# A change to a kernel

A Trainium2 kernel in raw Bass. Each change is traced through the code before it is run; then its result is given, and at the end why.

## The inputs

From the reference program:

~~~python
kernel_name = 'mk_adaln_d1_jaxref_r8_339c1e'
~~~

The reference program's inputs, by name, type and shape:

~~~text
L0_attn_x: float32 [4, 1024, 128]
L0_attn_Wq: float32 [128, 128]
L0_attn_Wk: float32 [128, 128]
L0_attn_Wv: float32 [128, 128]
L0_attn_Wf: float32 [16, 128]
L0_attn_Wg1: float32 [8, 128]
L0_attn_Wg2: float32 [128, 8]
L0_attn_ln_w: float32 [128]
L0_attn_Wo: float32 [128, 128]
L0_ffn_Wg: float32 [128, 8]
L0_ffn_bg: float32 [8]
L0_ffn_W1: float32 [8, 128, 512]
L0_ffn_b1: float32 [8, 512]
L0_ffn_W2: float32 [8, 512, 128]
L0_ffn_b2: float32 [8, 128]
L0_ffn_gamma: float32 [128]
L0_ffn_beta: float32 [128]
L0_c: float32 [4, 128]
L0_wmod: float32 [128, 768]
~~~

## The kernel

This version passes the check below. Parts that the changes do not touch are left out, as marked.

~~~python
from contextlib import ExitStack
import concourse.bass as bass
from concourse import mybir
F32 = mybir.dt.float32
BF16 = mybir.dt.bfloat16
I32 = mybir.dt.int32
ALU = mybir.AluOpType
ACT = mybir.ActivationFunctionType
AX = mybir.AxisListType.X
P = 128
B, N, D = 4, 1024, 128
H, HD = 16, 8
E, F = 8, 512
NT = N // P
U = NT * B
W = B * P
C = 32
NC = P // C
G = 4
HG = H // G
FC = F // P
TOK = 3 * P + H
NB = 2 * B * N // P + E
LOG_ZERO = -30000.0
EPS_LN, EPS_GATE, EPS_NORM = 1e-5, 1e-8, 1e-12
PAD = 1 << 20
ROWS = B * N
EW = F + FC + D
CONST_WIDTHS = [("ident", P), ("later", P), ("upto", P), ("before", P), ("ones", P), ("headsel", P),
# ... lines 30 to 35 left out
CONST_N = _at
def wait(eng, sem, value):
    if not (isinstance(value, int) and value <= 0):
        eng.wait_ge(sem, value)
def build(nc, x, wq_t, wk_t, wkv_t, wf_t, wg1, wg2_t, lnw, wo_t, wg, bg, w1, b1_t, w2, b2, gamma, beta, c_t, wmod,
          consts, out):
    ctx = ExitStack()
    with ctx:
        def sb(name, shape, dt=F32):
            return ctx.enter_context(nc.sbuf_tensor(name, shape, dt))
        def psum(name, shape, dt=F32):
            return ctx.enter_context(nc.psum_tensor(name, shape, dt))
        def sem(name):
            return ctx.enter_context(nc.semaphore(name))
        h2_rows = nc.dram_tensor("h2_rows", (ROWS, D), F32, kind="Internal").ap()
        y_rows = nc.dram_tensor("y_rows", (2 * ROWS, D), F32, kind="Internal").ap()
# ... lines 52 to 56 left out
        gz = sb("gz", [P, NT, B, P + H])
        wqs = sb("wqs", [P, P])
        wks = sb("wks", [P, P])
        wtok = sb("wtok", [P, TOK])
# ... lines 61 to 68 left out
        csil = sb("csil", [P, B])
        modT = sb("modT", [P, 2, B])
        mod = sb("mod", [P, 4, B, P])
        gam = sb("gam", [P, 2, P])
        epst = sb("epst", [P, 2])
# ... lines 74 to 77 left out
        ln = sb("ln", [P, 8, U])
        mean = sb("mean", [P, U])
        rstd = sb("rstd", [P, U])
        zf = sb("zf", [P, U * H])
        rk = sb("rk", [P, U * H])
# ... lines 83 to 86 left out
        WORK = 38 * W
        work = sb("work", [P, WORK])
        def ws(at, n):
            return work[:, at:at + n]
# ... lines 91 to 94 left out
        cbc = ws(10 * W, B * P).rearrange("p (b w) -> p b w", b=B)
        cur = [0]
        def take(n):
            cur[0] += n
            return ws(cur[0] - n, n)
# ... lines 100 to 103 left out
        R, EM, PR = ([take(W), take(W)] for _ in range(3))
# ... lines 105 to 110 left out
        za = o1
# ... lines 112 to 115 left out
        UE = U * E
        base = 0
        def at(n):
            nonlocal base
            base += n
            return ws(base - n, n)
# ... lines 122 to 148 left out
        GB = [at(W) for _ in range(2)]
# ... lines 150 to 154 left out
        def o1v(j):
            return (xn2, onT, h2)[j].rearrange("p (b w) -> p b w", b=B)
        def DBG(n):
            return xs[:, n].rearrange("p (b d) -> p b d", b=B)
        CA = {k: ct[:, a:a + n] for k, (a, n) in CONST_AT.items()}
        ident = CA["ident"]
        ps4x = psum("ps4x", [P, 4, 512])
        ps = [psum(f"ps{i}", [P, 512]) for i in range(4)] + [ps4x[:, i] for i in range(4)]
# ... lines 163 to 176 left out
        def S(n):
            return s[n]
        block = ctx.enter_context(nc.Block())
        def cols(t, start, n):
            return t[:, start:start + n] if isinstance(start, int) else t[:, bass.ds(start, n)]
        def kv_step(n, lo):
            if isinstance(n, int):
                return kv[:, n, :, lo:lo + P]
            return kv[:, bass.ds(n, 1), :, lo:lo + P].rearrange("p a b w -> p (a b) w")
        def gate_step(n):
            if isinstance(n, int):
                return gz[:, n, :, 0:P]
            return gz[:, bass.ds(n, 1), :, 0:P].rearrange("p a b w -> p (a b) w")
# ... lines 190 to 193 left out
        def step_view(t, n):
            return t[:, bass.ds(n, 1)].rearrange("p a w -> p (a w)") if not isinstance(n, int) else t[:, n]
# ... lines 196 to 200 left out
            def store_h2(q):
                sp.wait_ge(S("h2_ready"), q + 1)
                dst = h2_v[q] if isinstance(q, int) else h2_v[bass.ds(q, 1)].rearrange("a p b d -> (a p) b d")
                sp.dma_start(dst, h2.rearrange("p (b d) -> p b d", b=B)).then_inc(S("h2_stored"), 16)
# ... lines 205 to 230 left out
        W_LOADS = 11
        @block.scalar
        def _(act):
            act.dma_start(cs[:, :], c_t).then_inc(S("c_in"), 16)
            act.dma_start(wmods[:, :], wmod).then_inc(S("c_in"), 16)
            for dst, src in ((ct[:, :], consts), (wqs[:, :], wq_t), (wks[:, :], wk_t), (wtok[:, 0:2 * P], wkv_t),
                             (wtok[:, 3 * P:TOK], wf_t), (wg1s[:, :], wg1), (wg2s[:, :], wg2_t), (wos[:, :], wo_t),
                             (lnws[:, :], lnw), (wgs[:, :], wg), (bgs[:, :], bg.partition_broadcast(P))):
                act.dma_start(dst, src).then_inc(S("w_in"), 16)
            act.wait_ge(S("c_in"), 32)
            nc.scalar.activation(csil[:, :], cs[:, :], ACT.Silu).then_inc(S("csil_ready"), 1)
            act.wait_ge(S("eps_ready"), 1)
            act.wait_ge(S("var_ready"), 1)
            nc.scalar.activation(ln[:, 5], ln[:, 4], ACT.Sqrt, bias=epst[:, 0:1], scale=1.0 / P).then_inc(S("std_ready"), 1)
            def a_step(n):
                act.wait_ge(S("q_done"), n + 1)
                nc.scalar.activation(step_view(qT, n), ps[2][:, :], ACT.Silu).then_inc(S("q_evac"), 1)
                act.wait_ge(S("k_done"), n + 1)
                nc.scalar.activation(step_view(kT, n), ps[3][:, :], ACT.Silu).then_inc(S("k_evac"), 1)
                for b in range(B):
                    act.wait_ge(S("tok_done"), n * B + b + 1)
                    dst = kv[:, bass.ds(n, 1), b].rearrange("p a w -> p (a w)") if not isinstance(n, int) else kv[:, n, b]
                    nc.scalar.activation(dst, ps[4 + b][:, 0:2 * P], ACT.Silu).then_inc(S("kv_evac"), 1)
            for n in range(2):
                a_step(n)
            with act.Fori(1, NT // 2) as i:
                for m in range(2):
                    a_step(i * 2 + m)
            act.wait_ge(S("gz_evac"), U)
            for j in range(4):
                v = gz[:, 2 * j:2 * j + 2, :, 0:P].rearrange("p a b w -> p (a b) w")
                last = nc.scalar.activation(v, v, ACT.Sigmoid)
            last.then_inc(S("gate_ready"), 1)
            act.wait_ge(S("kss_cl"), 1)
            nc.scalar.activation(rk[:, :], rk[:, :], ACT.Sqrt).then_inc(S("ksqrt"), 1)
            act.wait_ge(S("za_ready"), 1)
            nc.scalar.activation(za, za, ACT.Exp, scale=-1.0).then_inc(S("ez_ready"), 1)
            act.wait_ge(S("ez_ready"), 1)
            nc.scalar.activation(za, za, ACT.Ln, bias=1.0).then_inc(S("lz_ready"), 1)
            act.wait_ge(S("g_done"), 1)
            nc.scalar.activation(eg[:, :], ps[0][:, :], ACT.Exp).then_inc(S("eg_ready"), 1)
            act.wait_ge(S("f_done"), 1)
            for b in range(B):
                last = nc.scalar.activation(ef[:, :].rearrange("p (n g b s) -> p b n g s", n=NT, g=G, b=B)[:, b],
# ... lines 275 to 278 left out
            def decay(t, b):
                act.wait_ge(S("D_done"), t + 1)
                wait(act, S("P_ready"), t - 1)
                nc.scalar.activation(EM[b % 2], ps[b % 2][:, :], ACT.Exp).then_inc(S("E_ready"), 1)
            def spread_q(n):
                wait(act, S("A_done"), n * B)
                for h in range(HG):
                    last = nc.scalar.activation(Qx[:, h * W:(h + 1) * W], step_view(qT, n), ACT.Copy, scale=CA["head_of"][:, h:h + 1])
                last.then_inc(S("Qx_ready"), 1)
            def evacuate_on(q):
                act.wait_ge(S("T1_done"), q + 1)
                wait(act, S("router_done"), q - 1)
                nc.scalar.activation(onT, ps[2][:, :], ACT.Copy).then_inc(S("onT_ready"), 1)
            def evacuate_h2(q):
                act.wait_ge(S("T2_done"), q + 1)
                act.wait_ge(S("Wo_done"), min(q + 2, NT) if isinstance(q, int) else q + 2)
                if isinstance(q, int) and q > NT - 3:
                    act.wait_ge(S("router_done"), q)
                nc.scalar.activation(h2T, ps[2][:, :], ACT.Copy).then_inc(S("h2T_ready"), 1)
            def spread_values(r, m, cs):
                act.wait_ge(S("vp_ready"), r + 1)
                wait(act, S("PV_done"), (r - 1) * B)
                for c in cs:
                    nc.scalar.activation(vx[m].rearrange("p (bg c w) -> p bg c w", c=NC, w=C)[:, :, c], vp.rearrange("p (bg w) -> p bg w", w=C),
                                         ACT.Copy, scale=CA["chunk_of"][:, c:c + 1]).then_inc(S("vx_ready"), 1)
            def act_step(n, m, A=True, Ct=True, more=True):
                t = n * B
                decay(t + 1, 1)
                if Ct: evacuate_h2(n - 3)
                if more: spread_values(n + 1, 1 - m, range(0, 2))
                decay(t + 2, 2)
                if more: spread_values(n + 1, 1 - m, range(2, NC))
                decay(t + 3, 3)
                if more: decay(t + 4, 0)
                if A: evacuate_on(n - 1)
                if more: spread_q(n + 1)
            act.wait_ge(S("w_in"), 16 * W_LOADS)
            act.wait_ge(S("q_evac"), NT)
            spread_q(0)
            spread_values(0, 0, range(NC))
            decay(0, 0)
            act_step(0, 0, A=False, Ct=False)
            act_step(1, 1, Ct=False)
            act_step(2, 0, Ct=False)
            with act.Fori(1, NT // 2 - 1) as i:
                for m in range(2):
                    act_step(i * 2 + 1 + m, 1 - m)
            act_step(NT - 1, 1, more=False)
            evacuate_h2(NT - 3)
            evacuate_on(NT - 1)
            evacuate_h2(NT - 2)
            evacuate_h2(NT - 1)
# ... lines 331 to 334 left out
            def expert(i):
                return act.value_load(ebi[0:1, i:i + 1].bitcast(I32) if isinstance(i, int) else ebi[0:1, bass.ds(i, 1)].bitcast(I32), min_val=0, max_val=E - 1)
            def take_expert(i, m):
                e = expert(i)
                wait(act, S("y_ready"), i - 3)
                nc.scalar.activation(w1e[m], wtab[:, bass.ds(e * EW, EW)], ACT.Copy).then_inc(S("w1e_ready"), 1)
            def gelu(i, m):
                act.wait_ge(S("h1_ready"), i + 1)
                wait(act, S("mm2_done"), i - 1)
                nc.scalar.activation(ge[m], h1[m], ACT.Gelu).then_inc(S("gelu_ready"), 1)
# ... lines 345 to 355 left out
            def share(n, j, m):
                act.wait_ge(S(f"y_in{m}"), 32 * (j + 1))
                wait(act, S("x3_ready"), n - 3)
                for b in range(B):
                    last = nc.scalar.activation(ysum[m][:, b * P:(b + 1) * P], cols(Y1, (n * B + b) * P, P), ACT.Copy, scale=cols(tw1, n * B + b, 1))
                last.then_inc(S("c1"), 1)
# ... lines 362 to 367 left out
        def _(pe):
            pe.wait_ge(S("c_in"), 32)
            pe.wait_ge(S("csil_ready"), 1)
            for i in range(2):
                last = nc.tensor.matmul(ps[0][:, 4 * i:4 * i + 4], wmods[:, i * D:(i + 1) * D], csil[:, :], start=True, stop=True)
            last.then_inc(S("modt_done"), 1)
            pe.wait_ge(S("w_in"), 16 * W_LOADS)
            nc.tensor.matmul(ps[1][:, 0:P], wg1s[:, :], wg2s[:, :], start=True, stop=True).then_inc(S("wgate_done"), 1)
            pe.wait_ge(S("cbc_ready"), 1)
            for b in range(B):
                last = nc.tensor.matmul(ps[4 + b][:, :], cbc[:, b], wmods[:, 2 * D:6 * D], start=True, stop=True)
            last.then_inc(S("mod_done"), 1)
            def transposes(n, m):
                wait(pe, S("xn_ready"), n * B + B)
                wait(pe, S("hT_ready"), (n - 1) * B)
                for b in range(B):
                    last = nc.tensor.transpose(ps[m][:, b * P:(b + 1) * P], xn[m][:, b * P:(b + 1) * P], ident)
                last.then_inc(S("xT_done"), 1)
            def projections(n, m):
                wait(pe, S("hT_ready"), (n + 1) * B)
                wait(pe, S("q_evac"), n)
                nc.tensor.matmul(ps[2][:, :], wqs[:, :], hT[m], start=True, stop=True).then_inc(S("q_done"), 1)
                wait(pe, S("k_evac"), n)
                nc.tensor.matmul(ps[3][:, :], wks[:, :], hT[m], start=True, stop=True).then_inc(S("k_done"), 1)
                for b in range(B):
                    wait(pe, S("kv_evac"), (n - 1) * B + b + 1)
                    wait(pe, S("gz_evac"), (n - 1) * B + b + 1)
                    nc.tensor.matmul(ps[4 + b][:, 0:TOK], hT[m][:, b * P:(b + 1) * P], wtok[:, :], start=True, stop=True).then_inc(S("tok_done"), 1)
            pe.wait_ge(S("modt_evac"), 1)
            pe.wait_ge(S("wgate_evac"), 1)
            transposes(0, 0)
            transposes(1, 1)
            pe.wait_ge(S("mod_evac"), 1)
            projections(0, 0)
            with pe.Fori(1, NT // 2) as i:
# ... lines 403 to 407 left out
            pe.wait_ge(S("f_ready"), 1)
            pe.wait_ge(S("gz_evac"), U)
            pe.wait_ge(S("k_evac"), NT)
            nc.tensor.matmul(ps[0][:, :], CA["later"], zf[:, :], start=True, stop=True).then_inc(S("g_done"), 1)
# ... lines 412 to 417 left out
            def open_group(dst):
                nc.tensor.matmul(dst, onebf[:, :], onebf[:, 0:1], start=True, stop=True)
            def state_updates(n, m):
                pe.wait_ge(S("kd_ready"), n + 1)
                pe.wait_ge(S("vx_ready"), (n + 1) * B)
                wait(pe, S("o1_ready"), n)
                for b in range(B):
                    for g in range(G):
                        at = b * P + g * C
                        last = nc.tensor.matmul(rowbank[g * C:(g + 1) * C, 0, b * P:(b + 1) * P], kd[m][:, at:at + C],
                                                vx[m][:, b * W + g * P:b * W + (g + 1) * P], start=True, stop=True)
                last.then_inc(S("U_done"), 1)
            def log_decay(t, b):
                pe.wait_ge(S("R_ready"), t + 1)
                wait(pe, S("E_ready"), t - 1)
                nc.tensor.matmul(ps[b % 2][:, :], CA["later"], R[b % 2], start=True, stop=False)
                nc.tensor.matmul(ps[b % 2][:, :], far[:, :], acausal[:, :], start=False, stop=True).then_inc(S("D_done"), 1)
# ... lines 435 to 449 left out
            def weighted_values(t, n, m, b):
                pe.wait_ge(S("P_ready"), t + 1)
                wait(pe, S("om_ready"), t)
                for g in range(G):
                    last = nc.tensor.matmul(ps[3][:, g * P:(g + 1) * P], vx[m][:, b * W + g * P:b * W + (g + 1) * P], PR[b % 2][:, g * P:(g + 1) * P],
                                            start=True, stop=True)
                last.then_inc(S("PV_done"), 1)
# ... lines 457 to 467 left out
            def turn_on(q):
                pe.wait_ge(S("on_ready"), q + 1)
                wait(pe, S("logits_ready"), q - 1)
                for b in range(B):
                    last = nc.tensor.transpose(ps[2][:, b * P:(b + 1) * P], on[:, b * P:(b + 1) * P], ident)
                last.then_inc(S("T1_done"), 1)
            def output_projection(q):
                pe.wait_ge(S("onT_ready"), q + 1)
                for b in range(B):
                    last = nc.tensor.matmul(ps[2][:, b * P:(b + 1) * P], onT[:, b * P:(b + 1) * P], wog[:, b], start=True, stop=True)
                last.then_inc(S("Wo_done"), 1)
            def turn_h2(q):
                pe.wait_ge(S("h2_ready"), q + 1)
                pe.wait_ge(S("x2_ready"), min(q + 2, NT) if isinstance(q, int) else q + 2)
                if isinstance(q, int) and q > NT - 3:
                    pe.wait_ge(S("logits_ready"), q)
                for b in range(B):
                    last = nc.tensor.transpose(ps[2][:, b * P:(b + 1) * P], h2[:, b * P:(b + 1) * P], ident)
                last.then_inc(S("T2_done"), 1)
            def router(q):
                pe.wait_ge(S("h2T_ready"), q + 1)
                for b in range(B):
                    last = nc.tensor.matmul(ps[2][:, b * E:(b + 1) * E], h2T[:, b * P:(b + 1) * P], wgs[:, :], start=True, stop=True)
                last.then_inc(S("router_done"), 1)
# ... lines 492 to 517 left out
            pe.wait_ge(S("wog_ready"), B)
            pe.wait_ge(S("eps_ready"), 3)
            pe_step(0, 0, A=False, Ct=False)
            pe_step(1, 1, Ct=False)
# ... lines 522 to 536 left out
            nc.tensor.matmul(ps[0][:, 0:UE], CA["before"], M, start=True, stop=True).then_inc(S("rank_done"), 1)
            nc.tensor.matmul(ps[1][:, 0:UE], CA["ones"], M, start=True, stop=True).then_inc(S("rank_done"), 1)
            pe.wait_ge(S("logits_ready"), NT)
            def place(i, m, first=False, last=False):
                pe.wait_ge(S("onehot_ready"), i + 1)
                for k in range(4):
                    mm = nc.tensor.matmul(ps[2][:, 0:NB], oneS[m][:, k * P:(k + 1) * P], oneB[m][:, k * NB:(k + 1) * NB],
                                          start=first and k == 0, stop=last and k == 3)
                mm.then_inc(S("inv_done"), 1)
# ... lines 546 to 555 left out
            def expert(i):
                return pe.value_load(ebi[0:1, i:i + 1].bitcast(I32) if isinstance(i, int) else ebi[0:1, bass.ds(i, 1)].bitcast(I32), min_val=0, max_val=E - 1)
            def turn_rows(i, j, m4):
                m = m4 % 2
                pe.wait_ge(S(f"gath{m4}"), 16 * (j + 1))
                wait(pe, S("xT_ready"), i - 1)
                nc.tensor.transpose(ps[m][:, 0:P], xg[m4], ident).then_inc(S("Tx_done"), 1)
            def hidden(i, m, m4):
                pe.wait_ge(S("w1e_ready"), i + 1)
                pe.wait_ge(S("xT_ready"), i + 1)
                wait(pe, S("h1_ready"), i - 1)
                for c in range(FC):
                    last = nc.tensor.matmul(ps[2 + m][:, c * P:(c + 1) * P], w1e[m4][:, c * P:(c + 1) * P], xTe[m], start=True, stop=True)
                last.then_inc(S("mm1_done"), 1)
            def result(i, m, e):
                pe.wait_ge(S("gelu_ready"), i + 1)
                wait(pe, S("y_ready"), i - 1)
                for c in range(FC):
                    last = nc.tensor.matmul(ps[4 + m][:, 0:P], ge[m][:, c * P:(c + 1) * P], w2s[:, bass.ds(e * F + c * P, P)], start=(c == 0), stop=(c == FC - 1))
                last.then_inc(S("mm2_done"), 1)
            def pe_block(i, j, m):
                e = expert(i - 2)
                turn_rows(i, j, m)
                hidden(i - 1, (m - 1) % 2, (m - 1) % 4)
                result(i - 2, m % 2, e)
# ... lines 581 to 584 left out
            pe_block(3, 0, 3)
            with pe.Fori(1, NB // 4) as j:
                for m in range(4):
                    pe_block(j * 4 + m, j, m)
            e = expert(NB - 2)
            hidden(NB - 1, 1, 3)
            result(NB - 2, 0, e)
            result(NB - 1, 1, expert(NB - 1))
        @block.vector
        def _(dve):
            nc.vector.memset(epst[:, 0:1], EPS_LN).then_inc(S("eps_ready"), 1)
            nc.vector.memset(epst[:, 1:2], -0.5).then_inc(S("eps_ready"), 1)
            nc.vector.memset(onebf[:, :], 1.0).then_inc(S("eps_ready"), 1)
            for half, name in enumerate(("x_lo", "x_hi")):
                dve.wait_ge(S(name), 16 * NT // 2)
                with dve.Fori(half * U // 2 // 4, (half + 1) * U // 2 // 4) as n:
                    for b in range(B):
                        nc.vector.bn_stats(st[:, bass.ds(n * B + b, 1)].rearrange("p a w -> p (a w)"),
                                           xs[:, bass.ds(n, 1), b * P:(b + 1) * P].rearrange("p a w -> p (a w)")).then_inc(S("st_ready"), 1)
            dve.wait_ge(S("st_ready"), U)
            nc.vector.tensor_tensor(ln[:, 0], st[:, :, 1], st[:, :, 4], ALU.add).then_inc(S("lnw1"), 1)
            nc.vector.tensor_tensor(ln[:, 1], st[:, :, 1], st[:, :, 4], ALU.subtract).then_inc(S("lnw1"), 1)
            nc.vector.tensor_tensor(ln[:, 2], st[:, :, 2], st[:, :, 5], ALU.add).then_inc(S("lnw1"), 1)
            dve.wait_ge(S("lnw1"), 3)
            nc.vector.tensor_tensor(ln[:, 3], ln[:, 1], ln[:, 1], ALU.mult).then_inc(S("lnw2"), 1)
            nc.vector.tensor_scalar(mean[:, :], ln[:, 0], 0.5, None, ALU.mult).then_inc(S("lnw2"), 1)
            dve.wait_ge(S("lnw2"), 1)
            nc.vector.scalar_tensor_tensor(out=ln[:, 4], in0=ln[:, 3], scalar=P / 4.0, in1=ln[:, 2], op0=ALU.mult, op1=ALU.add).then_inc(S("var_ready"), 1)
            dve.wait_ge(S("csil_ready"), 1)
            nc.vector.tensor_copy(cbc[:, :, :], csil[:, :].unsqueeze(2).to_broadcast([P, B, P])).then_inc(S("cbc_ready"), 1)
            dve.wait_ge(S("modt_done"), 1)
            nc.vector.tensor_copy(modT[:, 0], ps[0][:, 0:B])
            nc.vector.tensor_scalar(modT[:, 1], ps[0][:, B:2 * B], 1.0, None, ALU.add).then_inc(S("modt_evac"), 1)
            dve.wait_ge(S("wgate_done"), 1)
            nc.vector.tensor_copy(wtok[:, 2 * P:3 * P], ps[1][:, 0:P]).then_inc(S("wgate_evac"), 1)
            dve.wait_ge(S("std_ready"), 1)
            nc.vector.reciprocal(rstd[:, :], ln[:, 5]).then_inc(S("rstd_ready"), 1)
            dve.wait_ge(S("mod_done"), 1)
            for b in range(B):
                last = nc.vector.tensor_copy(mod[:, :, b], ps[4 + b][:, :].rearrange("p (j d) -> p j d", j=4))
            last.then_inc(S("mod_evac"), 1)
            dve.wait_ge(S("rstd_ready"), 1)
            dve.wait_ge(S("lnw2"), 2)
            dve.wait_ge(S("modt_evac"), 1)
            def col(t, n, b):
                return t[:, n * B + b:n * B + b + 1] if isinstance(n, int) else t[:, bass.ds(n * B + b, 1)]
            def normalize(n, m):
                wait(dve, S("xT_done"), n - 1)
                src = step_view(xs, n)
                for b in range(B):
                    nc.vector.tensor_scalar(xn[m][:, b * P:(b + 1) * P], src[:, b * P:(b + 1) * P], col(mean, n, b), col(rstd, n, b),
                                            ALU.subtract, ALU.mult).then_inc(S("xn_ready"), 1)
            def modulate(n, m):
                dve.wait_ge(S("xT_done"), n + 1)
                wait(dve, S("tok_done"), (n - 1) * B)
                for b in range(B):
                    nc.vector.tensor_scalar(hT[m][:, b * P:(b + 1) * P], ps[m][:, b * P:(b + 1) * P], modT[:, 1, b:b + 1], modT[:, 0, b:b + 1],
                                            ALU.mult, ALU.add).then_inc(S("hT_ready"), 1)
            def keep_gate(n):
                for b in range(B):
                    dve.wait_ge(S("kv_evac"), n * B + b + 1)
                    dst = gz[:, bass.ds(n, 1), b].rearrange("p a w -> p (a w)") if not isinstance(n, int) else gz[:, n, b]
                    nc.vector.tensor_copy(dst, ps[4 + b][:, 2 * P:TOK]).then_inc(S("gz_evac"), 1)
            def key_sums(n, m):
                dve.wait_ge(S("ksq_ready"), n + 1)
                w = B * H
                dst = rk[:, n * w:(n + 1) * w] if isinstance(n, int) else rk[:, bass.ds(n * w, w)]
                nc.vector.tensor_reduce(dst, ksq[m].rearrange("p (g d) -> p g d", d=HD), AX, ALU.add).then_inc(S("kss_ready"), 1)
            normalize(0, 0)
            normalize(1, 1)
            modulate(0, 0)
            modulate(1, 1)
            keep_gate(0)
            with dve.Fori(1, NT // 2) as i:
                for m in range(2):
                    n = i * 2 + m
                    normalize(n, m)
                    modulate(n, m)
                    keep_gate(n - 1)
                    key_sums(n - 2, m)
            keep_gate(NT - 1)
            key_sums(NT - 2, 0)
            key_sums(NT - 1, 1)
            dve.wait_ge(S("w_in"), 16 * W_LOADS)
            nc.vector.tensor_scalar(far[:, :].rearrange("p (c w) -> p c w", c=NC), CA["ident"][0:C, 0:C].unsqueeze(1).to_broadcast([C, NC, C]),
                                    LOG_ZERO, None, ALU.mult)
            nc.vector.tensor_scalar(acausal[:, :].rearrange("p (h i) -> p h i", h=H), CA["causal"][0:C].unsqueeze(1).to_broadcast([C, H, C]),
                                    -1.0, 1.0, ALU.mult, ALU.add).then_inc(S("far_ready"), 1)
            dve.wait_ge(S("kss_ready"), NT)
            nc.vector.tensor_scalar(rk[:, :], rk[:, :], EPS_NORM * EPS_NORM, None, ALU.max).then_inc(S("kss_cl"), 1)
            dve.wait_ge(S("gz_evac"), U)
            z = gz[:, :, :, P:P + H].rearrange("p n b h -> p (n b) h")
            za3 = za.rearrange("p (u h) -> p u h", h=H)
            nc.vector.scalar_tensor_tensor(out=za3, in0=z, scalar=-1.0, in1=z, op0=ALU.mult, op1=ALU.max).then_inc(S("za_ready"), 1)
            nc.vector.tensor_scalar(mod[:, 2], mod[:, 2], 1.0, None, ALU.add).then_inc(S("modfix3"), 1)
            for k, j in enumerate((0, 3)):
                nc.vector.scalar_tensor_tensor(out=o1v(0), in0=mod[:, j], scalar=-1.0, in1=mod[:, j], op0=ALU.mult, op1=ALU.max).then_inc(S("modfix"), 1)
                nc.vector.tensor_scalar(o1v(1), mod[:, j], 0.0, 2.0, ALU.is_ge, ALU.mult).then_inc(S("modfix"), 1)
                dve.wait_ge(S("modfix"), 2 * k + 2)
                nc.vector.tensor_scalar(o1v(2), o1v(0), 0.25, None, ALU.max).then_inc(S("modfix2"), 1)
                dve.wait_ge(S("modfix2"), k + 1)
                nc.vector.scalar_tensor_tensor(out=mod[:, j], in0=o1v(1), scalar=-1.0, in1=o1v(2), op0=ALU.add, op1=ALU.mult).then_inc(S("modfix3"), 1)
                dve.wait_ge(S("modfix3"), k + 2)
            for b in range(B):
                nc.vector.scalar_tensor_tensor(out=wog[:, b], in0=wos[:, :], scalar=lnws[:, 0:1], in1=mod[:, 0, b], op0=ALU.mult, op1=ALU.mult).then_inc(S("wog_ready"), 1)
            dve.wait_ge(S("lz_ready"), 1)
            nc.vector.scalar_tensor_tensor(out=zf[:, :].rearrange("p (u h) -> p u h", h=H), in0=z, scalar=0.0, in1=za3, op0=ALU.min,
                                           op1=ALU.subtract).then_inc(S("f_ready"), 1)
            dve.wait_ge(S("ksqrt"), 1)
            nc.vector.reciprocal(rk[:, :], rk[:, :]).then_inc(S("rk_ready"), 1)
            dve.wait_ge(S("tc_done"), 1)
            nc.vector.tensor_copy(tc[:, :], ps[2][0:H, 0:U * NC]).then_inc(S("tc_evac"), 1)
            def stage(n, m):
                wait(dve, S("A_done"), (n - 1) * B)
                nc.vector.tensor_copy(kTs[m], step_view(kT, n))
                wait(dve, S("inter_done"), n - 1)
                nc.vector.tensor_copy(qTs[m], step_view(qT, n)).then_inc(S("stage_ready"), 1)
            def take_updates(n):
                dve.wait_ge(S("U_done"), n + 1)
                wait(dve, S("S_step"), n * NC)
                nc.vector.tensor_tensor(Um.rearrange("p (c b w) -> p c b w", c=NC, b=B), rowbank[:, 0, :].rearrange("p (b c w) -> p c b w", b=B, c=NC),
                                        CA["blockmask"].unsqueeze(1).unsqueeze(1).to_broadcast([P, NC, B, C]), ALU.mult).then_inc(S("Um_ready"), 1)
            def state_chain(n, m, c):
                if c == 0:
# ... lines 709 to 717 left out
            def weigh(t, b):
                dve.wait_ge(S("A_done"), t + 1)
                dve.wait_ge(S("E_ready"), t + 1)
                wait(dve, S("PV_done"), t - 1)
                nc.vector.tensor_tensor(PR[b % 2].rearrange("p (g w) -> p g w", g=G), EM[b % 2].rearrange("p (g w) -> p g w", g=G),
                                        rowbank[:, :, 0:P], ALU.mult).then_inc(S("P_ready"), 1)
            def take_state_terms(n):
                dve.wait_ge(S("inter_done"), n + 1)
                wait(dve, S("o2_ready"), n)
                nc.vector.tensor_tensor(o1.rearrange("p (g q d) -> p g q d", g=G, d=HD), rowbank[:, :, 0:B * C].rearrange("p g (q d) -> p g q d", d=HD),
                                        cols(ef, n * B * H, B * H).rearrange("p (g q) -> p g q", g=G).unsqueeze(3).to_broadcast([P, G, B * HG, HD]),
                                        ALU.mult).then_inc(S("o1_ready"), 1)
            def take_values(t, n, b):
                dve.wait_ge(S("PV_done"), t + 1)
                wait(dve, S("osum_ready"), t)
                nc.vector.tensor_tensor(om.rearrange("p (g s i) -> p g s i", g=G, s=HG), ps[3][:, :].rearrange("p (g s i) -> p g s i", g=G, s=HG),
                                        CA["head_of"].unsqueeze(1).unsqueeze(3).to_broadcast([P, G, HG, C]), ALU.mult).then_inc(S("om_ready"), 1)
                dve.wait_ge(S("om_ready"), t + 1)
                if b == 0: wait(dve, S("ot_ready"), n)
                nc.vector.tensor_reduce(osum[:, b * P:(b + 1) * P].rearrange("p (g i) -> p g i", g=G), om.rearrange("p (g s i) -> p g i s", g=G, s=HG),
                                        AX, ALU.add).then_inc(S("osum_ready"), 1)
            def add_values(q):
                dve.wait_ge(S("osum_ready"), (q + 1) * B)
                wait(dve, S("o2_ready"), q)
                nc.vector.transpose(ot, osum).then_inc(S("ot_ready"), 1)
                dve.wait_ge(S("ot_ready"), q + 1)
                dve.wait_ge(S("o1_ready"), q + 1)
                wait(dve, S("T1_done"), q)
                nc.vector.tensor_tensor(o2.rearrange("p (b g w) -> p b g w", b=B, g=G), o1.rearrange("p (g b w) -> p b g w", b=B, g=G),
                                        ot.rearrange("p (b g w) -> p b g w", b=B, g=G), ALU.add).then_inc(S("o2_ready"), 1)
            def before_statistics(q, tag, src_ready):
                dve.wait_ge(S(src_ready), q + 1)
                wait(dve, S("sum" + tag), 4 * q)
            def statistics(q, k, tag, src):
# ... lines 752 to 758 left out
                L = lambda j: lnb[k][:, j * B:(j + 1) * B]
# ... lines 760 to 764 left out
                nc.vector.tensor_tensor(L(3), L(1), L(1), ALU.mult).then_inc(S("sq" + tag), 1)
                nc.vector.tensor_scalar(L(7), L(0), 0.5, None, ALU.mult).then_inc(S("sq" + tag), 1)
                dve.wait_ge(S("sq" + tag), 2 * q + 1)
                wait(dve, S("rstd" + tag), q - lag[tag])
                nc.vector.scalar_tensor_tensor(out=L(5), in0=L(3), scalar=P / 4.0, in1=L(2), op0=ALU.mult, op1=ALU.add).then_inc(S("sum" + tag), 1)
                dve.wait_ge(S("sum" + tag), 4 * q + 4)
                nc.vector.tensor_scalar(L(4), L(5), 1.0 / P, EPS_LN, ALU.mult, ALU.add).then_inc(S("var" + tag), 1)
            def scale_rows(q, k, tag, dst, src, done):
                dve.wait_ge(S("rstd" + tag), q + 1)
                dve.wait_ge(S("sq" + tag), 2 * q + 2)
                for b in range(B):
                    last = nc.vector.tensor_scalar(dst[:, b * P:(b + 1) * P], src[:, b * P:(b + 1) * P], lnb[k][:, 7 * B + b:7 * B + b + 1],
                                                   lnb[k][:, 6 * B + b:6 * B + b + 1], ALU.subtract, ALU.mult)
                last.then_inc(S(done), 1)
            def add_attention(q):
                dve.wait_ge(S("Wo_done"), q + 1)
                v = step_view(xs, q)
                nc.vector.tensor_tensor(v, v, ps[2][:, :], ALU.add).then_inc(S("x2_ready"), 1)
            def keep_logits(q):
                dve.wait_ge(S("router_done"), q + 1)
                nc.vector.tensor_tensor(cols(lg, q * B * E, B * E).rearrange("p (b e) -> p b e", b=B), ps[2][:, 0:B * E].rearrange("p (b e) -> p b e", b=B),
                                        bgs[:, :].unsqueeze(1).to_broadcast([P, B, E]), ALU.add).then_inc(S("logits_ready"), 1)
            def stats_A(q):
                before_statistics(q, "A", "o3_ready")
                statistics(q, 0, "A", o3)
            def stats_B(q):
                statistics(q, 1, "B", step_view(xs, q))
            def scale_A(q):
                scale_rows(q, 0, "A", on, o3, "on_ready")
            def scale_B(q):
                wait(dve, S("h2_ready"), q)
                scale_rows(q, 1, "B", xn2, step_view(xs, q), "xn2_ready")
# ... lines 797 to 848 left out
            def e3(t):
                return t.rearrange("p (u e) -> p u e", e=E)
            def eb(t):
                return t.unsqueeze(2).to_broadcast([P, U, E])
            steps = [0]
            def then(ins):
                steps[0] += 1
                ins.then_inc(S("r1"), 1)
                dve.wait_ge(S("r1"), steps[0])
            V = nc.vector
# ... lines 859 to 869 left out
            def choose(src, top, onehot):
                then(V.tensor_reduce(top, e3(src), AX, ALU.max))
                then(V.tensor_tensor(e3(key), e3(src), eb(top), ALU.is_equal))
                then(V.tensor_tensor(e3(key), e3(key), rank8, ALU.mult))
                then(V.tensor_reduce(k1, e3(key), AX, ALU.max))
                then(V.tensor_tensor(e3(onehot), rank8, eb(k1), ALU.is_equal))
# ... lines 876 to 914 left out
            def one_hots(i, m):
                wait(dve, S("inv_done"), i - 1)
                V.tensor_tensor(oneS[m].rearrange("p (k s) -> p k s", k=4), CA["slot_iota"].unsqueeze(1).to_broadcast([P, 4, P]),
                                cols(slf, 4 * i, 4).unsqueeze(2).to_broadcast([P, 4, P]), ALU.is_equal)
                for k in range(4):
                    last = V.tensor_scalar(oneB[m][:, k * NB:(k + 1) * NB], CA["block_iota"], cols(blkf, 4 * i + k, 1), cols(CA["dest"], 4 * i + k, 1),
                                           ALU.is_equal, ALU.mult)
                last.then_inc(S("onehot_ready"), 1)
# ... lines 923 to 933 left out
            dve.wait_ge(S("inv_evac"), 1)
            V.tensor_scalar(i32(src_i), i32(dst_i), ROWS - 1, None, ALU.bitwise_and).then_inc(S("inv_evac"), 1)
            dve.wait_ge(S("inv_evac"), 2)
            def read_index(i, j, m):
                wait(dve, S(f"gath{m}"), 16 * j)
                V.tensor_copy(i32(idg[m]), cols(i32(src_i), i, 1)).then_inc(S("idg_ready"), 1)
            def write_index(i, j, m4):
                wait(dve, S(f"y_stored{m4}"), 16 * j)
                V.tensor_copy(i32(idy[m4]), cols(i32(dst_i), i, 1))
            def take_rows(i, m):
                dve.wait_ge(S("Tx_done"), i + 1)
                wait(dve, S("mm1_done"), i - 1)
                V.tensor_copy(xTe[m], ps[m][:, 0:P]).then_inc(S("xT_ready"), 1)
            def bias1(i, m, m4):
                dve.wait_ge(S("mm1_done"), i + 1)
                wait(dve, S("gelu_ready"), i - 1)
                V.tensor_tensor(h1[m].rearrange("p (c t) -> p c t", c=FC), ps[2 + m][:, :].rearrange("p (c t) -> p c t", c=FC),
                                w1e[m4][:, F:F + FC].unsqueeze(2).to_broadcast([P, FC, P]), ALU.add).then_inc(S("h1_ready"), 1)
            def bias2(i, m4):
                dve.wait_ge(S("mm2_done"), i + 1)
                V.tensor_tensor(ye[m4], ps[4 + m4 % 2][:, 0:P], w1e[m4][:, F + FC:EW], ALU.add).then_inc(S("y_ready"), 1)
            def dve_block(i, j, m, more=True):
                take_rows(i, m % 2)
                bias1(i - 1, (m - 1) % 2, (m - 1) % 4)
                if more: read_index(i + 3, j + (m + 3) // 4, (m + 3) % 4)
                write_index(i - 2, j - (m < 2), (m - 2) % 4)
                bias2(i - 2, (m - 2) % 4)
# ... lines 961 to 977 left out
            def sum_rows(n, m):
                dve.wait_ge(S("c1"), n + 1)
                for b in range(B):
                    last = V.scalar_tensor_tensor(out=ysum[m][:, b * P:(b + 1) * P], in0=cols(Y2, (n * B + b) * P, P), scalar=cols(tw2, n * B + b, 1),
                                                  in1=ysum[m][:, b * P:(b + 1) * P], op0=ALU.mult, op1=ALU.add)
                last.then_inc(S("c2"), 1)
                dve.wait_ge(S("c2"), n + 1)
                statistics(n, 2 + m % 2, "C", ysum[m])
            def norm_rows(n, m):
                scale_rows(n, 2 + m % 2, "C", ysum[m], ysum[m], "c3")
                dve.wait_ge(S("c3"), n + 1)
                V.tensor_tensor(ysum[m], ysum[m], GB[0], ALU.mult).then_inc(S("c5"), 1)
# ... lines 990 to 997 left out
                    norm_rows(j * 4 + m - 1, (m - 1) % 4)
            norm_rows(NT - 1, 3)
        @block.gpsimd
        def _(pool):
            def squares(n, m):
                pool.wait_ge(S("kv_evac"), (n + 1) * B)
                wait(pool, S("kss_ready"), n - 1)
                src = kv[:, n, :, 0:P] if isinstance(n, int) else kv[:, bass.ds(n, 1), :, 0:P].rearrange("p a b w -> p (a b) w")
                nc.gpsimd.tensor_tensor(ksq[m].rearrange("p (b w) -> p b w", b=B), src, src, ALU.mult).then_inc(S("ksq_ready"), 1)
            squares(0, 0)
            squares(1, 1)
            with pool.Fori(1, NT // 2) as i:
                for m in range(2):
                    squares(i * 2 + m, m)
            def decay_rows(t, n, b):
                wait(pool, S("D_done"), t - 1)
                fcol = cols(zf, (n * B + b) * H, H).unsqueeze(2).to_broadcast([P, H, C])
                nc.gpsimd.tensor_tensor(R[b % 2].rearrange("p (h i) -> p h i", h=H), fcol,
                                        CA["causal"].unsqueeze(1).to_broadcast([P, H, C]), ALU.mult).then_inc(S("R_ready"), 1)
            def values(r, m):
                def by_head(t):
                    return cols(t, r * B * H, B * H).rearrange("p (b h) -> p b h", b=B).unsqueeze(3).to_broadcast([P, B, H, HD])
                wait(pool, S("U_done"), r - 1)
                nc.gpsimd.tensor_tensor(kd[m].rearrange("p (b h d) -> p b h d", b=B, h=H), kv_step(r, 0).rearrange("p b (h d) -> p b h d", h=H),
                                        by_head(eg), ALU.mult).then_inc(S("kd_ready"), 1)
                wait(pool, S("vx_ready"), r * B)
                nc.gpsimd.tensor_tensor(vp.rearrange("p (b h d) -> p b h d", b=B, h=H), kv_step(r, P).rearrange("p b (h d) -> p b h d", h=H),
                                        by_head(rk), ALU.mult).then_inc(S("vp_ready"), 1)
            def inverse_std(q, k, tag):
                pool.wait_ge(S("var" + tag), q + 1)
                wait(pool, S(scaled[tag]), q - lag[tag])
                nc.gpsimd.tensor_tensor(lnb[k][:, 6 * B:7 * B], lnb[k][:, 4 * B:5 * B], epst[:, 1:2].to_broadcast([P, B]), ALU.pow).then_inc(S("rstd" + tag), 1)
            def gate(q):
                pool.wait_ge(S("o2_ready"), q + 1)
                nc.gpsimd.tensor_tensor(o3.rearrange("p (b w) -> p b w", b=B), o2.rearrange("p (b w) -> p b w", b=B), gate_step(q),
                                        ALU.mult).then_inc(S("o3_ready"), 1)
            def modulate2(q):
                pool.wait_ge(S("xn2_ready"), q + 1)
                nc.gpsimd.tensor_tensor(h2t, xn2, mod[:, 2].rearrange("p b w -> p (b w)"), ALU.mult).then_inc(S("h2a_ready"), 1)
                pool.wait_ge(S("h2a_ready"), q + 1)
                wait(pool, S("T2_done"), q)
                wait(pool, S("h2_stored"), 16 * q)
                nc.gpsimd.tensor_tensor(h2, h2t, mod[:, 1].rearrange("p b w -> p (b w)"), ALU.add).then_inc(S("h2_ready"), 1)
            def pool_step(n, m, A=True, Bt=True, more=True):
                t = n * B
                decay_rows(t + 2, n, 2)
                if more: values(n + 1, 1 - m)
                decay_rows(t + 3, n, 3)
                if A: gate(n - 1)
                if more: decay_rows(t + 4, n + 1, 0)
                if Bt: inverse_std(n - 2, 1, "B")
                if A: inverse_std(n - 1, 0, "A")
                if more: decay_rows(t + 5, n + 1, 1)
                if Bt: modulate2(n - 2)
            pool.wait_ge(S("f_ready"), 1)
            decay_rows(0, 0, 0)
            decay_rows(1, 0, 1)
            pool.wait_ge(S("rk_ready"), 1)
            pool.wait_ge(S("eg_ready"), 1)
            values(0, 0)
            pool.wait_ge(S("gate_ready"), 1)
            pool.wait_ge(S("modfix3"), 2)
            pool.wait_ge(S("eps_ready"), 3)
            pool_step(0, 0, A=False, Bt=False)
            pool_step(1, 1, Bt=False)
            pool_step(2, 0)
            with pool.Fori(1, NT // 2 - 1) as i:
                for m in range(2):
                    pool_step(i * 2 + 1 + m, 1 - m)
            pool_step(NT - 1, 1, more=False)
            gate(NT - 1)
            inverse_std(NT - 2, 1, "B")
            modulate2(NT - 2)
            inverse_std(NT - 1, 0, "A")
# ... lines 1072 to 1080 left out
            with pool.Fori(0, NT) as n:
                nc.gpsimd.tensor_tensor(step_view(xs, n), step_view(xs, n), GB[1], ALU.add).then_inc(S("c4"), 1)
            bound = pool.alloc_register("bound")
            pool.reg_mov(bound, 2 * ROWS - 1)
            def gather(i, m):
                pool.wait_ge(S("idg_ready"), i + 1)
                wait(pool, S("Tx_done"), i - 3)
                pool.reg_alu(bound, bound, 1, op=ALU.bitwise_or)
                nc.gpsimd.indirect_dma_start(xg[m], None, h2_rows, bass.IndirectOffsetOnAxis(ap=idg[m].bitcast(I32), axis=0),
                                             bounds_check=bound, oob_is_err=False).then_inc(S(f"gath{m}"), 16)
            def scatter(i, m):
                pool.wait_ge(S("y_ready"), i + 1)
                pool.reg_alu(bound, bound, 1, op=ALU.bitwise_or)
                nc.gpsimd.indirect_dma_start(y_rows, bass.IndirectOffsetOnAxis(ap=idy[m].bitcast(I32), axis=0), ye[m], None,
                                             bounds_check=bound, oob_is_err=False).then_inc(S(f"y_stored{m}"), 16)
            def pool_block(i, m, more=True):
                if more: gather(i + 3, (m + 3) % 4)
                scatter(i - 2, (m - 2) % 4)
# ... lines 1099 to 1109 left out
            def residual(n, m):
                pool.wait_ge(S("c5"), n + 1)
                nc.gpsimd.tensor_tensor(step_view(xs, n), step_view(xs, n), ysum[m], ALU.add).then_inc(S("x3_ready"), 1)
            pool.wait_ge(S("c4"), NT)
            inverse_std(0, 2, "C")
# ... lines 1115 to 1143 left out
def kernel(**inputs):
# ... lines 1145 to 1159 left out
    args = [nc.dram_tensor(k, v.shape, mb.dt.from_np(v.dtype), kind="ExternalInput").ap() for k, v in arrays.items()]
    args.append(nc.dram_tensor("out_x", (B, N, D), F32, kind="ExternalOutput").ap())
# ... lines 1162 to 1165 left out
~~~

## The check

Each version is built for the chip and then run in the instruction-level simulator with its race detector on. The run must end, and the outputs must be finite and agree with the reference within bounds. A version can fail by a data race, a semaphore race, a deadlock, NaN or inf, wrong values, a read of memory that it has not written, or a refusal by the build. The simulator fills memory that was never written with NaN and refuses most reads of bytes that still belong to an earlier tile.

## Change 1, to the kernel above

~~~diff
--- before.py
+++ after.py
@@ -239,9 +239,10 @@
                 act.dma_start(dst, src).then_inc(S("w_in"), 16)
             act.wait_ge(S("c_in"), 32)
             nc.scalar.activation(csil[:, :], cs[:, :], ACT.Silu).then_inc(S("csil_ready"), 1)
-            act.wait_ge(S("eps_ready"), 1)
-            act.wait_ge(S("var_ready"), 1)
-            nc.scalar.activation(ln[:, 5], ln[:, 4], ACT.Sqrt, bias=epst[:, 0:1], scale=1.0 / P).then_inc(S("std_ready"), 1)
+            act.wait_ge(S("mod_done"), 1)
+            for b in range(B):
+                last = nc.scalar.activation(mod[:, :, b], ps[4 + b][:, :].rearrange("p (j d) -> p j d", j=4), ACT.Copy)
+            last.then_inc(S("mod_evac"), 1)
             def a_step(n):
                 act.wait_ge(S("q_done"), n + 1)
                 nc.scalar.activation(step_view(qT, n), ps[2][:, :], ACT.Silu).then_inc(S("q_evac"), 1)
@@ -256,13 +257,6 @@
             with act.Fori(1, NT // 2) as i:
                 for m in range(2):
                     a_step(i * 2 + m)
-            act.wait_ge(S("gz_evac"), U)
-            for j in range(4):
-                v = gz[:, 2 * j:2 * j + 2, :, 0:P].rearrange("p a b w -> p (a b) w")
-                last = nc.scalar.activation(v, v, ACT.Sigmoid)
-            last.then_inc(S("gate_ready"), 1)
-            act.wait_ge(S("kss_cl"), 1)
-            nc.scalar.activation(rk[:, :], rk[:, :], ACT.Sqrt).then_inc(S("ksqrt"), 1)
             act.wait_ge(S("za_ready"), 1)
             nc.scalar.activation(za, za, ACT.Exp, scale=-1.0).then_inc(S("ez_ready"), 1)
             act.wait_ge(S("ez_ready"), 1)
@@ -318,6 +312,11 @@
             spread_values(0, 0, range(NC))
             decay(0, 0)
             act_step(0, 0, A=False, Ct=False)
+            act.wait_ge(S("gz_evac"), U)
+            for j in range(4):
+                v = gz[:, 2 * j:2 * j + 2, :, 0:P].rearrange("p a b w -> p (a b) w")
+                last = nc.scalar.activation(v, v, ACT.Sigmoid)
+            last.then_inc(S("gate_ready"), 1)
             act_step(1, 1, Ct=False)
             act_step(2, 0, Ct=False)
             with act.Fori(1, NT // 2 - 1) as i:
@@ -595,7 +594,17 @@
             nc.vector.memset(epst[:, 0:1], EPS_LN).then_inc(S("eps_ready"), 1)
             nc.vector.memset(epst[:, 1:2], -0.5).then_inc(S("eps_ready"), 1)
             nc.vector.memset(onebf[:, :], 1.0).then_inc(S("eps_ready"), 1)
+            def conditioning():
+                dve.wait_ge(S("csil_ready"), 1)
+                nc.vector.tensor_copy(cbc[:, :, :], csil[:, :].unsqueeze(2).to_broadcast([P, B, P])).then_inc(S("cbc_ready"), 1)
+                dve.wait_ge(S("modt_done"), 1)
+                nc.vector.tensor_copy(modT[:, 0], ps[0][:, 0:B])
+                nc.vector.tensor_scalar(modT[:, 1], ps[0][:, B:2 * B], 1.0, None, ALU.add).then_inc(S("modt_evac"), 1)
+                dve.wait_ge(S("wgate_done"), 1)
+                nc.vector.tensor_copy(wtok[:, 2 * P:3 * P], ps[1][:, 0:P]).then_inc(S("wgate_evac"), 1)
             for half, name in enumerate(("x_lo", "x_hi")):
+                if half == 1:
+                    conditioning()
                 dve.wait_ge(S(name), 16 * NT // 2)
                 with dve.Fori(half * U // 2 // 4, (half + 1) * U // 2 // 4) as n:
                     for b in range(B):
@@ -609,22 +618,10 @@
             nc.vector.tensor_tensor(ln[:, 3], ln[:, 1], ln[:, 1], ALU.mult).then_inc(S("lnw2"), 1)
             nc.vector.tensor_scalar(mean[:, :], ln[:, 0], 0.5, None, ALU.mult).then_inc(S("lnw2"), 1)
             dve.wait_ge(S("lnw2"), 1)
-            nc.vector.scalar_tensor_tensor(out=ln[:, 4], in0=ln[:, 3], scalar=P / 4.0, in1=ln[:, 2], op0=ALU.mult, op1=ALU.add).then_inc(S("var_ready"), 1)
-            dve.wait_ge(S("csil_ready"), 1)
-            nc.vector.tensor_copy(cbc[:, :, :], csil[:, :].unsqueeze(2).to_broadcast([P, B, P])).then_inc(S("cbc_ready"), 1)
-            dve.wait_ge(S("modt_done"), 1)
-            nc.vector.tensor_copy(modT[:, 0], ps[0][:, 0:B])
-            nc.vector.tensor_scalar(modT[:, 1], ps[0][:, B:2 * B], 1.0, None, ALU.add).then_inc(S("modt_evac"), 1)
-            dve.wait_ge(S("wgate_done"), 1)
-            nc.vector.tensor_copy(wtok[:, 2 * P:3 * P], ps[1][:, 0:P]).then_inc(S("wgate_evac"), 1)
-            dve.wait_ge(S("std_ready"), 1)
-            nc.vector.reciprocal(rstd[:, :], ln[:, 5]).then_inc(S("rstd_ready"), 1)
-            dve.wait_ge(S("mod_done"), 1)
-            for b in range(B):
-                last = nc.vector.tensor_copy(mod[:, :, b], ps[4 + b][:, :].rearrange("p (j d) -> p j d", j=4))
-            last.then_inc(S("mod_evac"), 1)
+            nc.vector.scalar_tensor_tensor(out=ln[:, 4], in0=ln[:, 3], scalar=P / 4.0, in1=ln[:, 2], op0=ALU.mult, op1=ALU.add).then_inc(S("lnw2"), 1)
+            dve.wait_ge(S("lnw2"), 3)
+            nc.vector.tensor_scalar(ln[:, 5], ln[:, 4], 1.0 / P, EPS_LN, ALU.mult, ALU.add).then_inc(S("var_ready"), 1)
             dve.wait_ge(S("rstd_ready"), 1)
-            dve.wait_ge(S("lnw2"), 2)
             dve.wait_ge(S("modt_evac"), 1)
             def col(t, n, b):
                 return t[:, n * B + b:n * B + b + 1] if isinstance(n, int) else t[:, bass.ds(n * B + b, 1)]
@@ -654,28 +651,36 @@
             normalize(1, 1)
             modulate(0, 0)
             modulate(1, 1)
+            normalize(2, 0)
             keep_gate(0)
-            with dve.Fori(1, NT // 2) as i:
+            with dve.Fori(1, NT // 2 - 1) as i:
                 for m in range(2):
                     n = i * 2 + m
-                    normalize(n, m)
                     modulate(n, m)
+                    normalize(n + 1, 1 - m)
                     keep_gate(n - 1)
                     key_sums(n - 2, m)
+            modulate(NT - 2, 0)
+            normalize(NT - 1, 1)
+            keep_gate(NT - 3)
+            key_sums(NT - 4, 0)
+            modulate(NT - 1, 1)
+            keep_gate(NT - 2)
+            key_sums(NT - 3, 1)
             keep_gate(NT - 1)
             key_sums(NT - 2, 0)
             key_sums(NT - 1, 1)
+            dve.wait_ge(S("gz_evac"), U)
+            z = gz[:, :, :, P:P + H].rearrange("p n b h -> p (n b) h")
+            za3 = za.rearrange("p (u h) -> p u h", h=H)
+            nc.vector.scalar_tensor_tensor(out=za3, in0=z, scalar=-1.0, in1=z, op0=ALU.mult, op1=ALU.max).then_inc(S("za_ready"), 1)
+            dve.wait_ge(S("kss_ready"), NT)
+            nc.vector.tensor_scalar(rk[:, :], rk[:, :], EPS_NORM * EPS_NORM, None, ALU.max).then_inc(S("kss_cl"), 1)
             dve.wait_ge(S("w_in"), 16 * W_LOADS)
             nc.vector.tensor_scalar(far[:, :].rearrange("p (c w) -> p c w", c=NC), CA["ident"][0:C, 0:C].unsqueeze(1).to_broadcast([C, NC, C]),
                                     LOG_ZERO, None, ALU.mult)
             nc.vector.tensor_scalar(acausal[:, :].rearrange("p (h i) -> p h i", h=H), CA["causal"][0:C].unsqueeze(1).to_broadcast([C, H, C]),
                                     -1.0, 1.0, ALU.mult, ALU.add).then_inc(S("far_ready"), 1)
-            dve.wait_ge(S("kss_ready"), NT)
-            nc.vector.tensor_scalar(rk[:, :], rk[:, :], EPS_NORM * EPS_NORM, None, ALU.max).then_inc(S("kss_cl"), 1)
-            dve.wait_ge(S("gz_evac"), U)
-            z = gz[:, :, :, P:P + H].rearrange("p n b h -> p (n b) h")
-            za3 = za.rearrange("p (u h) -> p u h", h=H)
-            nc.vector.scalar_tensor_tensor(out=za3, in0=z, scalar=-1.0, in1=z, op0=ALU.mult, op1=ALU.max).then_inc(S("za_ready"), 1)
             nc.vector.tensor_scalar(mod[:, 2], mod[:, 2], 1.0, None, ALU.add).then_inc(S("modfix3"), 1)
             for k, j in enumerate((0, 3)):
                 nc.vector.scalar_tensor_tensor(out=o1v(0), in0=mod[:, j], scalar=-1.0, in1=mod[:, j], op0=ALU.mult, op1=ALU.max).then_inc(S("modfix"), 1)
@@ -690,8 +695,6 @@
             dve.wait_ge(S("lz_ready"), 1)
             nc.vector.scalar_tensor_tensor(out=zf[:, :].rearrange("p (u h) -> p u h", h=H), in0=z, scalar=0.0, in1=za3, op0=ALU.min,
                                            op1=ALU.subtract).then_inc(S("f_ready"), 1)
-            dve.wait_ge(S("ksqrt"), 1)
-            nc.vector.reciprocal(rk[:, :], rk[:, :]).then_inc(S("rk_ready"), 1)
             dve.wait_ge(S("tc_done"), 1)
             nc.vector.tensor_copy(tc[:, :], ps[2][0:H, 0:U * NC]).then_inc(S("tc_evac"), 1)
             def stage(n, m):
@@ -1004,11 +1007,16 @@
                 wait(pool, S("kss_ready"), n - 1)
                 src = kv[:, n, :, 0:P] if isinstance(n, int) else kv[:, bass.ds(n, 1), :, 0:P].rearrange("p a b w -> p (a b) w")
                 nc.gpsimd.tensor_tensor(ksq[m].rearrange("p (b w) -> p b w", b=B), src, src, ALU.mult).then_inc(S("ksq_ready"), 1)
+            pool.wait_ge(S("eps_ready"), 2)
+            pool.wait_ge(S("var_ready"), 1)
+            nc.gpsimd.tensor_tensor(rstd[:, :], ln[:, 5], epst[:, 1:2].to_broadcast([P, U]), ALU.pow).then_inc(S("rstd_ready"), 1)
             squares(0, 0)
             squares(1, 1)
             with pool.Fori(1, NT // 2) as i:
                 for m in range(2):
                     squares(i * 2 + m, m)
+            pool.wait_ge(S("kss_cl"), 1)
+            nc.gpsimd.tensor_tensor(rk[:, :], rk[:, :], epst[:, 1:2].to_broadcast([P, U * H]), ALU.pow).then_inc(S("rk_ready"), 1)
             def decay_rows(t, n, b):
                 wait(pool, S("D_done"), t - 1)
                 fcol = cols(zf, (n * B + b) * H, H).unsqueeze(2).to_broadcast([P, H, C])
~~~

### Trace

1. The hunks, in order.
   - ACT prologue: the Sqrt of `ln[:, 4]` into `ln[:, 5]` (`std_ready`) goes. The four copies of `ps[4 + b]` into `mod` (`mod_done`, `mod_evac`) come in.
   - ACT after `a_step`: the four Sigmoids on `gz` (`gz_evac`, `gate_ready`) and the Sqrt of `rk` (`kss_cl`, `ksqrt`) go.
   - ACT main phase: the Sigmoid block reappears between `act_step(0, 0, ...)` and `act_step(1, 1, ...)`.
   - DVE statistics: `conditioning()` (`cbc`, `modT`, `wtok`, banks `ps[0]` and `ps[1]`) runs between the two halves.
   - DVE variance: `ln[:, 4]` now increments `lnw2`; `ln[:, 5]` increments `var_ready`. The reciprocal and the `mod` evacuation go.
   - DVE loop: normalization runs one step further ahead, with a peeled tail.
   - DVE after the loop: `za` and the clamp of `rk` precede `far` and `acausal`. The reciprocal of `rk` goes.
   - Pool: `rstd` and `rk` are computed by `ALU.pow`.

2. Does the ACT prologue start? `csil_ready` needs only `c_in` at 32. ACT then waits for `mod_done`. PE gives that after `modt_done`, `w_in` at 176, `wgate_done` and `cbc_ready`. DVE gives `cbc_ready` in `conditioning()` after `csil_ready`. No link returns to an ACT instruction later than `csil`, so the chain closes. The last copy increments `mod_evac`, which PE meets at `pe.wait_ge(S("mod_evac"), 1)` before `projections(0, 0)` overwrites `ps[4 + b]`.

3. DVE no longer waits for `mod_done`; who orders its later update of `mod[:, 2]` after the ACT copies? PE waits for `mod_evac` before its projections. `modulate(2)` on DVE waits for `tok_done` at 4, which follows those projections. The update comes long after that, so the path ACT, PE, DVE orders it. The copies for b = 0, 1, 2 carry no increment; the Trainium skill, in "ScalarE: Activation LUTs" and its neighbouring pages, is not needed beyond one fact from "TensorE: Matmul & The Clock Gate", that the ScalarE queue is strict FIFO. The later ACT increments through `kv_evac`, which DVE also waits for, follow all four copies.

4. `cbc` sits at `10 * W`. `normalize(0, 0)` can now write `xn[0]` before the `mod` matmuls have read `cbc`. The offsets of `xn` are in left-out lines, so no overlap can be shown. `hT` is written after `xT_done`, and PE issues those transposes after the `mod` matmuls. The banks are safe too: PE waits for `modt_evac` and `wgate_evac` before transposing into `ps[0]` and `ps[1]`.

5. Variance counts. `lnw2` receives 1 from the square, 1 from `mean` and 1 from `ln[:, 4]`, which is 3. DVE waits for 3 and then writes `ln[:, 5]` as `ln4 / P + EPS_LN`. Pool waits for `var_ready` at 1 and `eps_ready` at 2. The second memset wrote -0.5 in `epst[:, 1:2]`. The pow gives one over the square root, as before, from SBUF operands only. DVE waits for `rstd_ready`, which also covers `mean` because the wait for 3 came before `var_ready`.

6. The DVE loop by hand, NT = 8. Before it: normalize 0, 1, 2; modulate 0, 1; keep 0. `normalize(2, 0)` waits for `xT_done` at 1, so `xn[0]` has been read.
   - First trip, i = 1: modulate 2, normalize 3, keep 1, sums 0; then modulate 3, normalize 4, keep 2, sums 1.
   - Last trip, i = 2: modulate 4, normalize 5, keep 3, sums 2; then modulate 5, normalize 6, keep 4, sums 3.
   - Tail: modulate 6, normalize 7, keep 5, sums 4; modulate 7, keep 6, sums 5; keep 7, sums 6 and 7.
   Every index appears once, and the slot is the parity each time. `normalize(7, 1)` waits for `xT_done` at 6, which covers step 5, the previous user of slot 1.

7. `rk`. `key_sums` fills it, `kss_ready` reaches 8, and DVE clamps it at 1e-24 and increments `kss_cl`. Pool applies the power -0.5, at most 1e12, and increments `rk_ready`; Pool then waits for `rk_ready` before `values(0, 0)`. Pool's wait for `kss_cl` follows all of its `squares`, so every `ksq_ready` has been given. ACT starts its Exp of `za` on `za_ready`, which needs only `gz_evac` at U = 32. Neither ACT nor DVE needs Pool past the squares for `f_ready`.

8. The moved Sigmoids. Who needs `gate_ready`? In Pool, the unchanged lines are `values(0, 0)`, then `pool.wait_ge(S("gate_ready"), 1)`, then `pool_step(0, 0, A=False, Bt=False)`. Pool therefore cannot begin step 0 before ACT has issued and completed the Sigmoids.

9. What must ACT finish before the Sigmoids? `act_step(0, 0, A=False, Ct=False)` leaves `more=True`. With t = 0 it runs:
   - `decay(1, 1)`: `D_done` at 2. PE needs `R_ready` at 2, and Pool has given 2 through `decay_rows(0, 0, 0)` and `decay_rows(1, 0, 1)`. This can pass, subject to PE's left-out step order.
   - `spread_values(1, 1, range(0, 2))`: `act.wait_ge(S("vp_ready"), r + 1)`, so `vp_ready` at 2.

10. Where is the second `vp_ready`? Only `values` increments it. `values(0, 0)` gives 1. The next call is `values(n + 1, 1 - m)` inside `pool_step(0, 0, ...)`, that is `values(1, 1)`. It lies behind the wait for `gate_ready`. So `vp_ready` stays at 1.

11. Is there another way through? The following ACT call, `decay(2, 2)`, would need `D_done` at 3 and so `R_ready` at 3, from `decay_rows(2, 0, 2)` in the same Pool step: a second closure of the same cycle. Could ACT reach the Sigmoids past the blocked wait? The wait is in ACT's own instruction stream and the Sigmoids stand after the whole of `act_step(0, 0)`. In the earlier version they stood before it, right after the projections, which is why Pool's wait was met.
    The cycle is ACT waiting for `vp_ready` 2, Pool waiting for `gate_ready` 1, and `gate_ready` behind ACT's wait. It depends on no timing.

12. Remaining place: Sigmoid writes `gz[..., 0:P]`, while DVE reads `z` from `gz[..., P:P + H]`. The columns are disjoint, so the later position adds no conflict there. The value of `gate_step(0)` is first needed in `gate(0)` of `pool_step(1, 1)`, but Pool's wait stands one step earlier.

13. Weighing. The numeric rewrites, the peeled loop and the `mod` move close on printed waits; the overlap of `xn` with `cbc` remains only an unseen possibility. The cycle of steps 8 to 11 is certain on every schedule, in the first step of the attention phase. The forecast is a run in which ACT and Pool stop on each other, with PE and DVE stalling behind them.

Verdict before the run: it deadlocks (chance of passing: 3 in 100).

### Result

The version deadlocked.

~~~text
DeadlockException: Deadlock detected!
simulate(): machine quiescent with 7 timeline(s) still parked — deadlock:
  Core 0: ACT waits for PL, PL waits for ACT.
  The program has branches, so an instruction said to be still to come may never run.
  Core 0: ACT is stuck at I-327 (Activation, kernel.py:296): vp_ready (Sem194) is 1 and must be >= 2. PL I-5199 (TensorTensor, kernel.py:1032) would add 1, but comes 4 instructions after I-5194, where PL is stuck; 4 more instructions would add to it.
  Core 0: PL is stuck at I-5194 (EventSemaphore, just before kernel.py:1023): gate_ready (Sem133) is 0 and must be >= 1. ACT I-350 (Activation, kernel.py:318) would add 1, but comes 18 instructions after I-327, where ACT is stuck.
  Core 0: DVE is stuck at I-3425 (EventSemaphore, just before kernel.py:725): A_done (Sem154) is 1 and must be >= 2. PE I-1072 (Matmult, kernel.py:447) would add 1, but comes 19 instructions after I-1052, where PE is stuck; 22 more instructions would add to it.
  Core 0: PE is stuck at I-1052 (EventSemaphore, just before kernel.py:432): R_ready (Sem192) is 2 and must be >= 3. PL I-5196 (TensorTensor, kernel.py:1023) would add 1, but comes 2 instructions after I-5194, where PL is stuck; 21 more instructions would add to it.
  Core 0: SP is stuck at I-5664 (FusedRegOps, just before kernel.py:204): h2_ready (Sem198) is 0 and must be >= 1. PL I-5244 (TensorTensor, kernel.py:1048) would add 1, but comes 27 instructions after I-5194, where PL is stuck; 5 more instructions would add to it.
~~~

## Trying a fix

Step 10 found it: ACT at I-327 wants `vp_ready` 2, whose adder, Pool I-5199 in `values(1, 1)`, follows I-5194, where Pool wants `gate_ready` 1. Step 12 names the gate's first reader, so Pool's wait moves before `pool_step(1, 1, Bt=False)` and the moved Sigmoids stay.

~~~diff
--- before.py
+++ after.py
@@ -1064,8 +1064,8 @@
             pool.wait_ge(S("eg_ready"), 1)
             values(0, 0)
-            pool.wait_ge(S("gate_ready"), 1)
             pool.wait_ge(S("modfix3"), 2)
             pool.wait_ge(S("eps_ready"), 3)
             pool_step(0, 0, A=False, Bt=False)
+            pool.wait_ge(S("gate_ready"), 1)
             pool_step(1, 1, Bt=False)
             pool_step(2, 0)
~~~

Pool's step 0 now gives `vp_ready` 2 and `R_ready` up to 6. ACT's step 0 needs only `vp_ready` 2 and, for `decay(4, 0)`, `D_done` 5, so it can reach the Sigmoids. `gate(0)` still follows `gate_ready`. `eg_ready` continues to order Pool behind ACT's earlier work. PE's left-out step order and buffer overlaps, or a later fault hidden by the stop, remain the risks; a pass is likely. Chance of passing: 87 in 100.

The patched version passed the check.

The pass confirms the cause and the new place of Pool's wait; it was not run on a chip. The patch cures the fault and gives up no part of change 1, whose hunks were not tested alone. The forecast's "needs only `vp_ready` 2" is false: ACT's step 0 also waits for `P_ready` up to 3 and, in `spread_q(1)`, `A_done` 4.

## Why change 1 failed

The rule comes from the code: a wait in an engine's own stream cannot be passed, so an increment behind it waits too. Before change 1 the Sigmoids stood ahead of the Exp that gives `eg_ready`, and needed nothing from Pool's step 0. A chip, not run, would hang too: the Trainium skill, "Debugging Trainium Hangs", names unsatisfiable semaphore waits as a cause.

The trace in hindsight. The forecast was right, and steps 8 to 10 decided it. Step 11's second closure, `R_ready` at 3, is where PE stands. Recounted: `lnw2` reaches 3, `w_in` 16 × 11 = 176, `normalize(7, 1)` waits for 6, and the loop with its tail covers steps 0 to 7 once each. Step 9 rested on PE's left-out step order for `D_done` at 2; ACT parked at the later `vp_ready` wait settles it. Step 7's "needs only `gz_evac` at U = 32" is too narrow: `za_ready` also stands behind the `key_sums` calls in DVE's stream, which wait for `ksq_ready` up to 8 from Pool's squares; its conclusion about `f_ready` holds. Step 4 left open whether `xn` overlaps `cbc`. The patched version has the same order there and raised no race, which settles it for the simulator only.

To carry over. When a block that gives a semaphore is moved later in one engine's stream, find every wait for that semaphore, and check that nothing the block now stands behind needs, directly or through further engines, work that comes after such a wait.
